# A change to a kernel

A Trainium2 kernel in raw Bass. Each change is traced through the code before it is run; then its result is given, and at the end why.

## The inputs

From the reference program:

~~~python
kernel_name = 'mk_prb_d1_jaxref_r8_3d9be5'
~~~

The reference program's inputs, by name, type and shape:

~~~text
L0_attn_x: float32 [16, 256, 128]
L0_attn_Wq: float32 [8, 8]
L0_attn_Wk: float32 [8, 8]
L0_attn_Wv: float32 [8, 8]
L0_ffn_gate_w: float32 [128, 16]
L0_ffn_gate_b: float32 [16]
L0_ffn_w1: float32 [16, 128, 176]
L0_ffn_b1: float32 [16, 176]
L0_ffn_w3: float32 [16, 128, 176]
L0_ffn_b3: float32 [16, 176]
L0_ffn_w2: float32 [16, 176, 128]
L0_ffn_b2: float32 [16, 128]
L0_ffn_sw1: float32 [128, 352]
L0_ffn_sb1: float32 [352]
L0_ffn_sw3: float32 [128, 352]
L0_ffn_sb3: float32 [352]
L0_ffn_sw2: float32 [352, 128]
L0_ffn_sb2: float32 [128]
~~~

## The kernel

This version passes the check below. Parts that the changes do not touch are left out, as marked.

~~~python
import concourse.bass as bass
from concourse import mybir
from contextlib import ExitStack
ALU = mybir.AluOpType
ACT = mybir.ActivationFunctionType
AX = mybir.AxisListType
F32 = mybir.dt.float32
F32R = mybir.dt.float32r
BF16 = mybir.dt.bfloat16
I32 = mybir.dt.int32
U32 = mybir.dt.uint32
P = 128
C, T = 16, 256
N = C * T
NT = N // P
GT = 4
NG = NT // GT
GW = GT * P
QT = 2 * GT
POOLED = (4, 5)
HT = NT // 2
H, D = 16, 8
NE, F = 16, 176
FH = F // 2
FP = 96
SP3 = 112
F2 = 2 * F
SF = 352
SCH = [(0, 128), (128, 128), (256, 96)]
NB = len(SCH)
NS = (2 * N + NE * (P - 1)) // P
UN = 20
FULL = 17
HELD = 4
EHELD = 8
NP = (NS + 1) // 2
UP_BANK = (0, 2)
X_BANK, AT_BANK, DN_BANK = (2, 5), 7, (6, 4)
ROW = P + 16
TOK, CWT = P + 1, P + 2
RS = N // P + 1
ND = NS - 2 * N // P
NSL = NE * RS + ND
NZ = NE + ND
CL, NC = 2, NT // 2
YX = 8
DONE = (HT, HT + 8, HT + 12, HT + 14, NT)
LV = len(DONE) + 1
TAIL = tuple((c, 2) for c in range(0, C - 2, 2)) + ((C - 2, 1), (C - 1, 1))
LOOP_ADDS = (0, 1, 2, 3, 4)
TAIL_PE = 5
TAIL_DVE = (6, 7, 8)
ADD_AT = tuple(range(64, 84))
COVER = tuple((2 * t * P + NE * (P - 1)) // P for t in DONE)
FETCH = {67: (0,), 69: (1,), 71: (2,), 73: (3,)}
FINAL = {6: 3, 7: 4, 8: 5}
LOOPED = 60
NW = 11
KEPT = 5
WP = P - 1
EARLY = ((2, 3), (5, 6))
EG = 7
G_BANK = (4, 7)
PACE_UP = {0: 4, 1: 5, 4: 6, 14: 8, 18: 9, 20: 10, 23: 11, 25: 12, 27: 13, 42: 16, 43: 17, 48: 18, 49: 19, 54: 20, 56: 21, 58: 22, 59: 23, 62: 24}
PACE_Y = {12: 1, 17: 2, 22: 3, 28: 4, 29: 5, 34: 6, 35: 7, 37: 8}
PACE_Z = {10: 1, 16: 2, 39: 4, 46: 5, 52: 6}
EPS = 1e-5
BIG = 3.0e38
WQ = NE * F2 // NW
NBIAS = NE * F2
K_ID, K_BLK, K_U, K_ONE = 0, 128, 256, 384
K_REV = 512
K_SLOT = K_REV + NE
K_EOFF = K_SLOT + 1
K_TOK = K_EOFF + NE
K_TOK2 = K_TOK + NT
K_PAD = K_TOK2 + NT
K_RND = K_PAD + NZ
K_STEP = K_RND + LV * NE
K_GW = K_STEP + LV * NE
K_GB = K_GW + NE
K_SB = K_GB + NE
K_HL = K_SB + 2 * NB
K_FIN = K_HL + NE
K_FINB = K_FIN + UN
KW = K_FINB + UN
WARM = 9
NY = 2 * N + NZ * P
class Chain:
    def __init__(self, eng, sem):
        self.eng, self.sem, self.base, self.n = eng, sem, 0, 0
    def did(self, ins):
        ins.then_inc(self.sem, 1)
        self.n += 1
    def sync(self, ins=None):
        if ins is not None:
            self.did(ins)
        self.eng.wait_ge(self.sem, self.base + self.n)
    def turn(self, start, it, per):
        self.base, self.n = start + it * per, 0
    def after(self, total):
        self.base, self.n = 0, total
def build(nc, d):
    ctx = ExitStack()
    with ctx:
        def sb(name, shape, dt=F32):
            return ctx.enter_context(nc.sbuf_tensor(name, shape, dt))
        def sem(name):
            return ctx.enter_context(nc.semaphore(name))
        xslot = nc.dram_tensor("xslot", (NSL * P, ROW), F32).ap()
        ydram = nc.dram_tensor("ydram", (NY, P), F32).ap()
        vdram = nc.dram_tensor("vdram", (1, C * P), F32).ap()
        bdram = nc.dram_tensor("bdram", (2, NBIAS), F32).ap()
        wdram = nc.dram_tensor("wdram", (1, NBIAS), F32).ap()
# ... lines 115 to 117 left out
        X = sb("X", [P, NT, P])
        XR = sb("XR", [P, NT, ROW])
        xnT = sb("xnT", [P, N])
        prod = sb("prod", [P, 2, GW])
        st = sb("st", [P, NT, 6])
        mv = sb("mv", [P, NT, 2])
        rstd = sb("rstd", [P, NT])
        eps = sb("eps", [P, 2])
        eob = sb("eob", [2, NE], BF16)
        fzb = sb("fzb", [P, NZ * ROW])
        fz = fzb[:]
        xsum = sb("xsum", [P, C])
        wbd = sb("wbd", [P, 3, P])
        mbd = sb("mbd", [P, P])
        sw13 = sb("sw13", [P, 2 * SF])
        sw1, sw3 = sw13[:, 0:SF], sw13[:, SF:2 * SF]
        sw2 = sb("sw2", [P, NB, P])
        gw, gb = kc[:, K_GW:K_GW + NE], kc[0:1, K_GB:K_GB + NE]
        sbc = kc[:, K_SB:K_SB + 2 * NB].rearrange("p (c k) -> p c k", k=2)
        fw = sb("fw", [P, NE * (F2 + 2 * P)])
        w13 = fw[:, 0:NE * F2]
        w2 = fw[0:FP, NE * F2:NE * (F2 + 2 * P)]
        braw = sb("braw", [P, NBIAS // P])
        wneg = sb("wneg", [P, NBIAS // P])
        bhi = sb("bhi", [P, NBIAS // P], F32R)
        blo = sb("blo", [P, NBIAS // P], F32R)
        w13h = sb("w13h", [P, NE * F2], F32R)
        w13l = sb("w13l", [P, NE * F2], F32R)
        rxh = sb("rxh", [P, 4, P], F32R)
        rxl = sb("rxl", [P, 4, P], F32R)
# ... lines 148 to 167 left out
        padr = sb("padr", [1, NE], I32)
        fin = sb("fin", [1, len(FINAL) * UN], I32)
        finf = sb("finf", [1, len(FINAL) * UN])
        sS = sb("sS", [P, 2, NB, GW])
        sG = w13l[:].bitcast(F32)[:, 0:2 * NB * GW].rearrange("p (b c w) -> p b c w", b=2, c=NB)
        vS = sb("vS", [C, P])
        def landing(c, w):
            flat, n = (XR[:].rearrange("p t r -> p (t r)"), c) if c < YX else (xnT, c - YX)
            return flat[:, n * 2 * CL * P:(n + w) * 2 * CL * P].rearrange("p (t k e) -> p t k e", k=2, e=P)
        RX = fw[:, 0:UN * ROW].rearrange("p (u r) -> p u r", r=ROW)
        prod_w = prod[:].rearrange("p b w -> p (b w)")
        sg = prod_w[:, 2 * P:2 * P + 4 * F].rearrange("p (b w) -> p b w", b=4)
        ra = sS[:, 0].rearrange("p c w -> p (c w)")[:, 0:4 * F].rearrange("p (b w) -> p b w", b=4)
        yb = fw[:, UN * ROW:UN * (ROW + P)].rearrange("p (u e) -> p u e", e=P)
        turned = sS[:, 1].rearrange("p c w -> p (c w)")[:, 0:8 * P]
        raT = turned[0:FH + 1].rearrange("p (b w) -> p b w", b=2)
        PS = ctx.enter_context(nc.psum_tensor("PS", [P, 8, 512], F32))
        MX, MX2, R1, R2, SUM, CW1, CW2 = range(7)
        ident = kc[:, K_ID:K_ID + P]
        rev_b = kc[:, K_REV:K_REV + NE].rearrange("p (a e) -> p a e", a=1).to_broadcast([P, HT, NE])
        def over_e(col):
            return col.rearrange("p (t a) -> p t a", a=1).to_broadcast([P, HT, NE])
        l_x = [sem(f"l_x{g}") for g in range(NG)]
        l_kc, l_ws, l_sw, l_s2, l_w2, l_b = (sem(n) for n in ("l_kc", "l_ws", "l_sw", "l_s2", "l_w2", "l_b"))
        cd, ca, cp = sem("cd"), sem("ca"), sem("cp")
        k_fz, k_bf, k_wbd, k_mbd, k_bh, k_bl, k_keep, k_warm = (sem(n) for n in ("k_fz", "k_bf", "k_wbd", "k_mbd", "k_bh", "k_bl", "k_keep", "k_warm"))
        d_bst, d_bup, d_fill, d_vs, d_vb = (sem(n) for n in ("d_bst", "d_bup", "d_fill", "d_vs", "d_vb"))
        s_var, s_std, s_rs, s_xn, s_xp, s_tp, s_xt = (sem(n) for n in ("s_var", "s_std", "s_rs", "s_xn", "s_xp", "s_tp", "s_xt"))
        s_gl, s_y, s_pr, s_m2 = (sem(n) for n in ("s_gl", "s_y", "s_pr", "s_m2"))
        s_lg, s_dl, s_ds, s_exg, s_exa, s_v, s_vs = (sem(n) for n in ("s_lg", "s_dl", "s_ds", "s_exg", "s_exa", "s_v", "s_vs"))
        s_cum, s_tot, s_rk, s_em, s_idx, s_cw, s_pad, s_sl, s_slt = (
            sem(n) for n in ("s_cum", "s_tot", "s_rk", "s_em", "s_idx", "s_cw", "s_pad", "s_sl", "s_slt"))
        s_up, s_sg, s_si, s_sm, s_z, s_za = (sem(n) for n in ("s_up", "s_sg", "s_si", "s_sm", "s_z", "s_za"))
        s_at, s_ax = sem("s_at"), sem("s_ax")
        k_s1, k_r1 = (sem(n) for n in ("k_s1", "k_r1"))
        d_sc = [[[sem(f"d_sc{k}{h}{q}") for q in range(2)] for h in range(2)] for k in range(2)]
        d_rx = [sem(f"d_rx{u}") for u in range(UN)]
        d_y = [sem(f"d_y{u}") for u in range(UN)]
        r_tp, r_xh, r_xl, r_up, r_sg, r_a, r_at, r_att, r_dn, r_y = (
            sem(n) for n in ("r_tp", "r_xh", "r_xl", "r_up", "r_sg", "r_a", "r_at", "r_att", "r_dn", "r_y"))
        d_yl = [sem(f"d_yl{i}") for i in range(len(TAIL))]
        d_o = sem("d_o")
        r_f, r_fs = sem("r_f"), sem("r_fs")
        s_fin, s_l1, s_l2 = sem("s_fin"), sem("s_l1"), sem("s_l2")
        p_gate = sem("p_gate")
        s_wh, s_wl = sem("s_wh"), sem("s_wl")
        l_wn, k_wn, d_wn, d_wb, d_wa = (sem(n) for n in ("l_wn", "k_wn", "d_wn", "d_wb", "d_wa"))
# ... lines 215 to 219 left out
        xs_v = xslot.rearrange("(s p) r -> s p r", p=P)
        def steps(run, between={}):
            for p in range(-1, NP + 2):
                if p in between:
                    between[p]()
                run(p)
        def has(p):
            return 0 <= p < NP
        def width(p):
            return min(2, NS - 2 * p)
        def ups(p, lo, hi):
            return PS[:, UP_BANK[p % 2]:UP_BANK[p % 2] + width(p), lo:hi]
        def x_bank(p):
            return PS[:, X_BANK[p > 0], 0:width(p) * P]
        block = ctx.enter_context(nc.Block(no_gpsimd_drain=True))
        @block.sync
        def _(sp):
            def load_x(g):
                sp.dma_start(X[:, g * GT:(g + 1) * GT, :].rearrange("p (c b) e -> p c (b e)", b=CL),
                             x_v[:, g * GT // CL:(g + 1) * GT // CL, :]).then_inc(l_x[g], 16)
            for g in range(2):
# ... lines 241 to 248 left out
            sp.dma_start(wbd[:].rearrange("p a b -> p (a b)"), d["wqk"]).then_inc(l_ws, 16)
            sp.dma_start(sw2[:, 0:2, :], d["sw2"][0:256, :].rearrange("(c p) n -> p c n", p=P)).then_inc(l_s2, 16)
            sp.dma_start(sw2[0:SP3, 2, :], d["sw2"][256:256 + SP3, :]).then_inc(l_s2, 16)
            sp.dma_start(braw[:], d["biases"]).then_inc(l_b, 16)
            sp.wait_ge(k_wn, 1)
            sp.dma_start(wdram.rearrange("a (p w) -> (a p) w", p=P), wneg[:]).then_inc(d_wn, 16)
            sp.wait_ge(k_fz, 2)
            fz_v = fz.rearrange("p (q r) -> p q r", r=ROW)
            sp.dma_start(xs_v[NE * RS:NSL].rearrange("s p r -> p s r"), fz_v[:, NE:NZ, :]).then_inc(d_fill, 16)
            sp.wait_ge(d_wn, 16)
            sp.dma_start(w13, wdram.to_broadcast([P, NBIAS])).then_inc(d_wb, 16)
            sp.dma_start(w2, d["w2"]).then_inc(l_w2, 16)
            sp.wait_ge(k_bl, 1)
            for k, part in enumerate((bhi, blo)):
                sp.dma_start(bdram[k].rearrange("(p w) -> p w", p=P), part[:].bitcast(F32)).then_inc(d_bst, 16)
            sp.wait_ge(s_vs, 1)
            sp.dma_start(vdram.rearrange("a (c e) -> (a c) e", c=C), vS[:]).then_inc(d_vs, 16)
            pad = sp.alloc_register("pad")
# ... lines 267 to 271 left out
            sp.wait_ge(d_vs, 16)
            sp.wait_ge(s_idx, 4)
            sp.wait_ge(s_cw, 4)
            sp.dma_start(Vb.rearrange("p c e -> p (c e)"), vdram.to_broadcast([P, C * P])).then_inc(d_vb, 16)
            sp.wait_ge(d_bst, 32)
            sp.wait_ge(d_fill, 16 + 16 * NE)
            sp.dma_start(w13h[WP:P, :].bitcast(F32), bdram[0:1, :]).then_inc(d_bup, 16)
            sp.wait_ge(s_sm, 2 * NB)
            sp.dma_start(w13l[WP:P, :].bitcast(F32), bdram[1:2, :]).then_inc(d_bup, 16)
            def scattered(h):
                for k in range(2):
                    for q in range(2):
                        sp.wait_ge(d_sc[k][h][q], 16 * QT)
            held = [sp.alloc_register(f"slot{v}") for v in range(HELD)]
            def load(j, u, used):
                at = slice(j, j + 1) if isinstance(j, int) else bass.ds(j, 1)
                sp.reg_load(held[u % HELD], emi[1:2, at])
                if used is not None:
# ... lines 290 to 306 left out
            def fetch(i):
                c, w = TAIL[i]
                sp.dma_start(landing(c, w), y_v[:, c * CL:(c + w) * CL, :, :]).then_inc(d_yl[i], 16)
# ... lines 310 to 324 left out
            def landed(i):
                for j in range(COVER[1], COVER[FINAL[i] - 1]):
                    sp.wait_ge(d_y[j % UN], last[i][j])
            def store_added(i):
                c, w = TAIL[i]
                sp.wait_ge(s_l2, 2 * LOOP_ADDS.index(i) + 2)
                sp.dma_start(out_v[:, c:c + w, :],
                             X[:, c * CL:(c + w) * CL, :].rearrange("p (c b) e -> p c (b e)", b=CL)).then_inc(d_o, 16)
# ... lines 333 to 349 left out
        def _(pool):
            ch = Chain(pool, cp)
            def gate():
                pool.sem_inc(p_gate, 1)
            ch.sync(pool.memset(keep, 1.0))
            pool.memset(keep[:, :, 0:1], 0.0).then_inc(k_keep, 1)
            pool.memset(fz, 0.0).then_inc(k_fz, 1)
            pool.memset(XR[:, :, CWT + 1:ROW], 0.0)
            pool.memset(XR[:, :, P:P + 1], 1.0)
            pool.wait_ge(l_wn, 16)
            pool.tensor_scalar(wneg[:], wneg[:], -1.0, None, ALU.mult).then_inc(k_wn, 1)
            pool.wait_ge(l_kc, 16)
            pool.tensor_copy(lbf[:], kc[:, K_U:K_U + P])
            pool.tensor_copy(eob[:], kc[0:2, K_HL:K_HL + NE])
            pool.tensor_copy(obf[:], kc[:, K_ONE:K_ONE + P]).then_inc(k_bf, 1)
            pool.wait_ge(k_fz, 1)
            pool.tensor_copy(fz.rearrange("p (s r) -> p s r", r=ROW)[:, :, TOK:TOK + 1].bitcast(I32),
                             kc[:, K_PAD:K_PAD + NZ].bitcast(I32).rearrange("p (s a) -> p s a", a=1)).then_inc(k_fz, 1)
            ch.did(pool.tensor_copy(XR[:, :, TOK:TOK + 1].bitcast(I32),
                                    kc[:, K_TOK:K_TOK + NT].bitcast(I32).rearrange("p (s a) -> p s a", a=1)))
            pool.tensor_copy(alt[:, :, 0:1].bitcast(I32),
                             kc[:, K_TOK2:K_TOK2 + NT].bitcast(I32).rearrange("p (s a) -> p s a", a=1)).then_inc(k_tok, 1)
            pool.wait_ge(l_ws, 16)
            pool.tensor_tensor(wbd[:], wbd[:], kc[:, K_BLK:K_BLK + P].rearrange("p (a b) -> p a b", a=1)
                               .to_broadcast([P, 3, P]), ALU.mult).then_inc(k_wbd, 1)
            for g in POOLED:
                pool.wait_ge(s_rs, g // 2 + 1)
                for t in range(g * GT, (g + 1) * GT):
                    ins = pool.tensor_scalar(XR[:, t, 0:P], X[:, t, :], mv[:, t, 0:1], rstd[:, t:t + 1],
                                             ALU.subtract, ALU.mult)
                ins.then_inc(s_xp, 1)
            pool.wait_ge(d_wb, 16)
            pool.dma_start(w13, d["w13"], accum_op=ALU.add, max_dma_last_dim=NBIAS).then_inc(d_wa, 16)
            ch.sync()
            n = 0
            for h in range(2):
                for k in range(2):
                    pool.wait_ge(s_idx, 2 * h + k + 1)
                    pool.wait_ge(s_cw, 2 * h + k + 1)
                    for q in range(2):
                        part = slice(h * HT + q * QT, h * HT + (q + 1) * QT)
                        if k == 1:
                            pool.wait_ge(s_alt, 2 * (2 * h + q) + 2)
                        for t in range(part.start, part.stop):
                            if n in PACE_UP:
                                pool.wait_ge(s_up, PACE_UP[n])
                            if n in PACE_Y:
                                pool.wait_ge(s_y, PACE_Y[n])
                            if n in PACE_Z:
                                pool.wait_ge(s_z, PACE_Z[n])
                            pool.indirect_dma_start(xslot, bass.IndirectOffsetOnAxis(ap=idx[:, k, t:t + 1], axis=0),
                                                    XR[:, t, :], None).then_inc(d_sc[k][h][q], 16)
                            n += 1
            for p in range(NP):
                pool.wait_ge(r_y, p + 1)
                for j in range(2 * p, 2 * p + width(p)):
                    v = j % UN
                    gate()
                    pool.indirect_dma_start(ydram, bass.IndirectOffsetOnAxis(ap=RX[:, v, TOK:TOK + 1].bitcast(I32), axis=0),
                                            yb[:, v, :], None).then_inc(d_y[v], 16)
        @block.vector
        def _(dve):
# ... lines 412 to 420 left out
            def invert(q):
                dve.wait_ge(s_std, q + 1)
                v = rstd[:, q * QT:(q + 1) * QT]
                dve.reciprocal(v, v).then_inc(s_rs, 1)
            def norm(g):
                dve.wait_ge(s_rs, g // 2 + 1)
                for t in range(g * GT, (g + 1) * GT):
                    ins = dve.tensor_scalar(XR[:, t, 0:P], X[:, t, :], mv[:, t, 0:1], rstd[:, t:t + 1],
                                            ALU.subtract, ALU.mult)
                ins.then_inc(s_xn, 1)
            def half(h):
                return slice(h * HT, (h + 1) * HT)
            def flat(v, h):
                return v[:, half(h)].rearrange("p t e -> p (t e)")
            def first(h):
                v = half(h)
                at = PS[:, G_BANK[h], 0:HT * NE].rearrange("p (t e) -> p t e", e=NE)
                dve.wait_ge(s_gl, (h + 1) * NG // 2)
                ch.sync(dve.tensor_reduce(sm[:, MX, v], at, AX.X, ALU.max))
                dve.tensor_tensor(lg[:, v], at, over_e(sm[:, MX, v]), ALU.subtract).then_inc(s_dl, 1)
                dve.wait_ge(s_dl, h + 1)
                ch.sync(dve.scalar_tensor_tensor(out=eq[:, v], in0=lg[:, v], scalar=0.0, in1=rev_b,
                                                 op0=ALU.is_equal, op1=ALU.mult))
                ch.sync(dve.tensor_reduce(sm[:, R1, v], eq[:, v], AX.X, ALU.max))
                ch.sync(dve.tensor_tensor(m1[:, v], over_e(sm[:, R1, v]), rev_b, ALU.is_equal))
                ch.sync(dve.scalar_tensor_tensor(out=flat(lg2, h), in0=flat(m1, h), scalar=-BIG, in1=flat(lg, h),
                                                 op0=ALU.mult, op1=ALU.add))
            def second(h):
                v = half(h)
                dve.tensor_reduce(sm[:, MX2, v], lg2[:, v], AX.X, ALU.max).then_inc(s_m2, 1)
                dve.wait_ge(s_m2, h + 1)
                ch.sync(dve.tensor_tensor(eq[:, v], lg2[:, v], over_e(sm[:, MX2, v]), ALU.is_equal))
                ch.sync(dve.tensor_tensor(eq[:, v], eq[:, v], rev_b, ALU.mult))
            def third(h):
                v = half(h)
                ch.sync(dve.tensor_reduce(sm[:, R2, v], eq[:, v], AX.X, ALU.max))
                ch.sync(dve.tensor_tensor(m2[:, v], over_e(sm[:, R2, v]), rev_b, ALU.is_equal))
                ch.sync(dve.tensor_tensor(mbf[:, h], m1[:, v].rearrange("p t e -> p e t"),
                                          m2[:, v].rearrange("p t e -> p e t"), ALU.add))
            def weigh(h):
                v = half(h)
                dve.wait_ge(s_exg, 2 * h + 2)
                ch.sync(dve.tensor_reduce(sm[:, SUM, v], ex[:, v], AX.X, ALU.add))
                dve.reciprocal(XR[:, v, CWT:CWT + 1], sm[:, SUM, v].rearrange("p (t a) -> p t a", a=1)).then_inc(s_cw, 1)
                dve.wait_ge(s_cw, 2 * h + 1)
                dve.tensor_tensor(alt[:, v, 1:2], sm[:, CW2, v].rearrange("p (t a) -> p t a", a=1),
                                  XR[:, v, CWT:CWT + 1], ALU.mult).then_inc(s_cw, 1)
            def rank(h):
                dve.wait_ge(k_keep, 1)
                dve.tensor_tensor_scan(cum[:, h].rearrange("p e t -> p (e t)"), keep.rearrange("p e t -> p (e t)"),
                                       mbf[:, h].rearrange("p e t -> p (e t)"), 0.0, ALU.mult, ALU.add).then_inc(s_cum, 1)
            def index(k, h):
                v = half(h)
# ... lines 474 to 477 left out
                ch.sync(dve.tensor_tensor(eq[:, v], PS[:, 4, h * HT * NE:(h + 1) * HT * NE].rearrange("p (e t) -> p t e", e=NE),
                                          m[:, v], ALU.mult))
                dve.tensor_reduce(idx[:, k, v], eq[:, v], AX.X, ALU.max).then_inc(s_idx, 1)
            dve.memset(eps[:], EPS).then_inc(k_warm, 1)
            dve.memset(prod[:, 0, 0:2 * P], 1.0).then_inc(k_warm, 1)
            dve.memset(sS[96:128, :, 2, :], 1.0).then_inc(k_s1, 1)
            stats(0)
            stats(1)
# ... lines 486 to 510 left out
            def slot_table():
# ... lines 512 to 514 left out
                dve.wait_ge(s_tot, 1)
                dve.tensor_tensor(padr[:], PS[0:1, 4, (LV - 1) * NE:LV * NE], kc[0:1, K_EOFF:K_EOFF + NE], ALU.add).then_inc(s_pad, 1)
                ch.sync(dve.tensor_tensor(ntl[:], PS[:, 4, 0:LV * NE], kc[:, K_RND:K_RND + LV * NE], ALU.add))
                ch.sync(dve.tensor_scalar(ntl[:], ntl[:], 7, None, ALU.arith_shift_right))
# ... lines 519 to 530 left out
                ch.sync(dve.tensor_scalar(slf[:, 0:1], slf[:, 0:1], float(NE - 1), None, ALU.min))
                dve.tensor_tensor(slf[:, 1:2], slf[:, 1:2], slot_no, ALU.add).then_inc(s_sl, 1)
            def final_waits():
                reach = se[0:1, 1, :].rearrange("p (k e) -> p k e", e=NE)[:, LV - len(FINAL):LV, NE - 1:NE].to_broadcast([1, len(FINAL), UN])
# ... lines 535 to 537 left out
                dve.scalar_tensor_tensor(out=fin[:].rearrange("p (k j) -> p k j", j=UN),
                                         in0=finf[:].rearrange("p (k j) -> p k j", j=UN), scalar=16.0, in1=base,
                                         op0=ALU.mult, op1=ALU.add).then_inc(s_fin, 1)
            def second_place(h, q):
                v = slice(h * HT + q * QT, h * HT + (q + 1) * QT)
                dve.wait_ge(k_tok, 1)
                dve.wait_ge(d_sc[0][h][q], 16 * QT)
                dve.tensor_copy(XR[:, v, TOK:TOK + 1].bitcast(I32), alt[:, v, 0:1].bitcast(I32)).then_inc(s_alt, 1)
                dve.wait_ge(s_cw, 2 * h + 2)
                dve.tensor_copy(XR[:, v, CWT:CWT + 1], alt[:, v, 1:2]).then_inc(s_alt, 1)
            def slots():
                dve.wait_ge(s_slt, 1)
                dve.tensor_copy(emi[:], PS[0:2, 4, LV * NE:LV * NE + NS]).then_inc(s_em, 1)
            def gated(g, b):
                for c, (_, m) in enumerate(SCH):
                    dve.wait_ge(s_si, g * NB + c + 1)
                    for w in (slice(0, GW // 2), slice(GW // 2, GW)):
                        ins = dve.tensor_tensor(sS[0:m, b, c, w], sS[0:m, b, c, w], sG[0:m, b, c, w], ALU.mult)
                    ins.then_inc(s_sm, 1)
            def gated_up(g, c):
                m, k, b = SCH[c][1], (c + g) % 2, g % 2
                dve.wait_ge(s_sg, g * NB + c + 2 * NB + 1)
                dve.scalar_tensor_tensor(out=sS[0:m, b, c, :], in0=PS[0:m, 2 + k, :], scalar=sbc[0:m, c, 1:2],
                                         in1=sS[0:m, b, c, :], op0=ALU.add, op1=ALU.mult).then_inc(s_sm, 1)
            def add_z(g):
                dve.wait_ge(s_z, g + 1)
                v = X[:, g * GT:(g + 1) * GT, :].rearrange("p t e -> p (t e)")
                dve.tensor_tensor(v, PS[:, 5 if g < 2 else 4, :], v, ALU.add).then_inc(s_za, 1)
            def attend_product(g, k):
                c = g * 2 + k
                prv = pr[:, c, :].rearrange("p (b h) -> p b h", b=2).rearrange(
                    "p b (h a) -> p b h a", a=1).to_broadcast([P, 2, H, D])
                vbv = Vb[:, c:c + 1, :].rearrange("p a (h e) -> p a h e", h=H).to_broadcast([P, 2, H, D])
                return dve.tensor_tensor(ap[:, k, :].rearrange("p (b h e) -> p b h e", b=2, h=H), prv, vbv, ALU.mult)
            def attend_part(n):
                c = n // 2
                if n % 2 == 0:
                    if c >= 2:
                        dve.wait_ge(s_ax, c - 1)
                    attend_product(c // 2, c % 2).then_inc(s_at, 1)
                else:
                    dve.wait_ge(s_at, c + 1)
                    dve.wait_ge(s_za, c // 2 + 1)
                    v = X[:, c * CL:(c + 1) * CL, :].rearrange("p t e -> p (t e)")
                    dve.tensor_tensor(v, ap[:, c % 2, :], v, ALU.add).then_inc(s_ax, 1)
            def score(g):
                dve.wait_ge(s_y, g + 1)
# ... lines 585 to 589 left out
            def tally(g):
                dve.wait_ge(s_pr, g + 1)
                ch.did(dve.tensor_reduce(sc[:, g * GT * H:(g + 1) * GT * H],
                                         prod[:, g % 2, :].rearrange("p (r d) -> p r d", d=D), AX.X, ALU.add))
# ... lines 594 to 605 left out
            def shares():
                dve.wait_ge(s_exa, 1)
                ch.sync(dve.tensor_reduce(mxa[:], pr.rearrange("p c r -> p r c"), AX.X, ALU.add))
                ch.sync(dve.reciprocal(mxa[:], mxa[:]))
                ch.sync(dve.tensor_tensor(pr, pr,
                                          mxa[:].rearrange("p (a r) -> p a r", a=1).to_broadcast([P, C, 2 * H]), ALU.mult))
                dve.wait_ge(d_vb, 16)
            gated(0, 0)
            first(1)
            add_z(0)
            second(1)
            gated(1, 1)
            weigh(1)
            gated_up(2, 0)
            third(1)
            gated_up(2, 1)
            rank(1)
            add_z(1)
            score(0)
            second_place(0, 0)
# ... lines 626 to 680 left out
            dve.wait_ge(s_wl, NW)
            def run(p):
                if has(p + 1):
                    q, w = 2 * ((p + 1) % 2), width(p + 1)
                    dve.wait_ge(r_xh, p + 2)
                    dve.tensor_tensor(rxl[:, q:q + w, :].rearrange("p b e -> p (b e)"), x_bank(p + 1),
                                      rxh[:, q:q + w, :].rearrange("p b e -> p (b e)").bitcast(F32), ALU.subtract).then_inc(r_xl, 1)
                if has(p):
                    q, w = 2 * (p % 2), width(p)
                    dve.wait_ge(r_sg, p + 1)
                    dve.tensor_tensor(ra[:, q:q + w, :], sg[:, q:q + w, :], ups(p, F, F2), ALU.mult).then_inc(r_a, 1)
                if has(p - 2):
                    w, v = width(p - 2), 2 * (p - 2) % UN
                    dve.wait_ge(r_dn, p - 1)
                    dve.tensor_tensor(yb[:, v:v + w, :], PS[:, DN_BANK[p % 2], 0:w * P].rearrange("p (b e) -> p b e", e=P),
                                      RX[:, v:v + w, CWT:CWT + 1].to_broadcast([P, w, P]), ALU.mult).then_inc(r_y, 1)
            def dense_six():
                add_z(6)
            def add_rows(n):
# ... lines 700 to 703 left out
                if k:
                    dve.wait_ge(s_l1, n // 2 + 1)
                else:
                    dve.wait_ge(d_yl[i], 16)
                dve.tensor_tensor(o, rows, o, ALU.add).then_inc(s_l2 if k else s_l1, 1)
            for p in range(-1, NP + 2):
                if p == 0:
                    dense_six()
                if p == 1:
                    second_place(1, 1)
                    add_z(7)
                    dve.memset(turned[64:96], 1.0).then_inc(k_r1, 1)
                run(p)
                if 2 <= p < 2 + C:
                    attend_part(2 * p - 4)
                    attend_part(2 * p - 3)
                for n, at in enumerate(ADD_AT):
                    if at // 2 == p:
                        add_rows(n)
            for n, i in enumerate(TAIL_DVE):
                c, w = TAIL[i]
                o = X[:, c * CL:(c + w) * CL, :]
                dve.wait_ge(d_yl[i], 16)
                dve.tensor_tensor(o, landing(c, w)[:, :, 0, :], o, ALU.add).then_inc(s_f1, 1)
                dve.wait_ge(s_f1, n + 1)
                dve.tensor_tensor(o, o, landing(c, w)[:, :, 1, :], ALU.add).then_inc(s_f2, 1)
        @block.scalar
        def _(act):
            def early(n):
                g, c = n // NB, n % NB
                m = SCH[c][1]
                act.wait_ge(s_up, n + 1)
                act.activation(sS[0:m, g, c, :], PS[0:m, EARLY[n % 2][0], :], ACT.Identity, bias=sbc[0:m, c, 0:1]).then_inc(s_sg, 1)
                act.activation(sG[0:m, g, c, :], PS[0:m, EARLY[n % 2][1], :], ACT.Identity, bias=sbc[0:m, c, 1:2]).then_inc(s_sg, 1)
            def silus(g):
                for c, (_, m) in enumerate(SCH):
                    act.wait_ge(s_sg, 2 * (g * NB + c) + 2)
                    act.activation(sS[0:m, g, c, :], sS[0:m, g, c, :], ACT.Silu).then_inc(s_si, 1)
            def shifted_exp(h):
                act.wait_ge(s_dl, h + 1)
                v = slice(h * HT, (h + 1) * HT)
                act.activation(ex[:, v, :].rearrange("p t e -> p (t e)"), lg[:, v, :].rearrange("p t e -> p (t e)"), ACT.Exp).then_inc(s_exg, 1)
            def deviation(q):
                act.wait_ge(s_var, 2 * q + 2)
                act.activation(rstd[:, q * QT:(q + 1) * QT], mv[:, q * QT:(q + 1) * QT, 1], ACT.Sqrt,
                               bias=eps[:, 0:1]).then_inc(s_std, 1)
            def copies(g):
                act.wait_ge(s_tp, g + 1)
                for k in range(2):
                    act.activation(xnT[:, g * GW + k * T:g * GW + (k + 1) * T], PS[:, g % 2, k * T:(k + 1) * T],
                                   ACT.Copy, accum_out=xsum[:, 2 * g + k:2 * g + k + 1]).then_inc(s_xt, 1)
            def second_exp(h):
                act.wait_ge(s_m2, h + 1)
                act.activation(sm[:, CW2, h * HT:(h + 1) * HT], sm[:, MX2, h * HT:(h + 1) * HT], ACT.Exp).then_inc(s_exg, 1)
            def gates(g, c):
                m, b = SCH[c][1], g % 2
                k = (c + g) % 2
                act.wait_ge(s_up, g * NB + c + 1)
                act.activation(sS[0:m, b, c, :], PS[0:m, k, :], ACT.Silu, bias=sbc[0:m, c, 0:1]).then_inc(s_sg, 1)
            def high(q):
                if q == 0:
                    act.wait_ge(d_wa, 16)
                cols = slice(q * WQ, (q + 1) * WQ)
                act.activation(w13h[0:WP, cols], w13[0:WP, cols], ACT.Copy).then_inc(s_wh, 1)
            act.wait_ge(k_warm, 1)
            act.activation(eps[:, 1:2], eps[:, 0:1], ACT.Sqrt)
# ... lines 770 to 787 left out
            act.wait_ge(l_b, 16)
            act.activation(bhi[:], braw[:], ACT.Copy).then_inc(k_bh, 1)
            silus(0)
            copies(6)
            copies(7)
            early(5)
            act.wait_ge(k_mbd, 1)
            act.activation(mbd[:], PS[:, 0, 0:P], ACT.Copy).then_inc(k_mbd, 1)
            act.wait_ge(s_v, 1)
            act.activation(vS[:], PS[0:C, 1, 0:P], ACT.Copy).then_inc(s_vs, 1)
            silus(1)
            shifted_exp(1)
            second_exp(1)
            act.wait_ge(s_z, 1)
            gates(2, 0)
            gates(2, 1)
            gates(2, 2)
            act.wait_ge(s_z, 2)
            gates(3, 0)
            high(0)
            gates(3, 1)
            high(1)
            gates(3, 2)
            high(2)
            high(3)
            act.wait_ge(s_z, 3)
            gates(4, 0)
            gates(4, 1)
            gates(4, 2)
            high(4)
            act.wait_ge(s_ds, 1)
            act.activation(pr.rearrange("p c r -> p (c r)"), sd[:].rearrange("p c r -> p (c r)"), ACT.Exp,
                           scale=float(P) ** -0.5).then_inc(s_exa, 1)
            act.wait_ge(s_z, 4)
            gates(5, 0)
            gates(5, 1)
            high(5)
            gates(5, 2)
            act.wait_ge(s_z, 5)
            gates(6, 0)
            high(6)
            high(7)
            gates(6, 1)
            gates(6, 2)
            high(8)
            act.wait_ge(s_z, 6)
            gates(7, 0)
            gates(7, 1)
            high(9)
            gates(7, 2)
            high(10)
            def run(p):
                if has(p + 1):
                    q, w = 2 * ((p + 1) % 2), width(p + 1)
                    act.wait_ge(r_tp, p + 2)
                    act.activation(rxh[:, q:q + w, :].rearrange("p b e -> p (b e)"), x_bank(p + 1),
                                   ACT.Copy).then_inc(r_xh, 1)
                if has(p):
                    q, w = 2 * (p % 2), width(p)
                    act.wait_ge(r_up, p + 1)
                    act.activation(sg[:, q:q + w, :], ups(p, 0, F), ACT.Silu).then_inc(r_sg, 1)
                if has(p - 1):
                    b, w = (p - 1) % 2, width(p - 1)
                    act.wait_ge(r_at, p)
                    if p == 1:
                        act.wait_ge(k_r1, 1)
                    act.activation(raT[0:FH, b, 0:2 * w * P], PS[0:FH, AT_BANK, 0:2 * w * P], ACT.Copy).then_inc(r_att, 1)
            steps(run)
            c, w = TAIL[TAIL_PE]
            act.wait_ge(r_f, 1)
            act.activation(X[:, c * CL:(c + w) * CL, :].rearrange("p t e -> p (t e)"), PS[:, 0, :], ACT.Copy).then_inc(r_fs, 1)
            act.wait_ge(r_fs, 1)
            act.dma_start(out_v[:, c:c + w, :],
                          X[:, c * CL:(c + w) * CL, :].rearrange("p (c b) e -> p c (b e)", b=CL)).then_inc(d_o, 16)
# ... lines 862 to 866 left out
        def _(pe):
# ... lines 868 to 877 left out
            def bias(h):
                pe.matmul(PS[:, G_BANK[h], 0:HT * NE].rearrange("p (t e) -> p t e", e=NE), kc[0:1, K_ONE:K_ONE + P],
                          gb.rearrange("p (a e) -> p a e", a=1).to_broadcast([1, HT, NE]), start=True, stop=False)
# ... lines 881 to 886 left out
            def rank(h):
                at = PS[:, 4, h * HT * NE:(h + 1) * HT * NE].rearrange("p (e t) -> p e t", e=NE)
                pe.wait_ge(k_bf, 1)
                pe.wait_ge(s_cum, h + 1)
                pe.matmul(at, lbf[:], mbf[:, h], start=True, stop=False)
                pe.matmul(at, obf[0:2, :], eob[:].rearrange("p (e a) -> p e a", a=1).to_broadcast([2, NE, HT]), start=False, stop=False)
                if h:
                    pe.matmul(at, obf[:], cum[:, 0, :, HT - 1:HT].to_broadcast([P, NE, HT]), start=False, stop=False)
                pe.matmul(at, obf[:], cum[:, h], start=False, stop=True).then_inc(s_rk, 1)
            def project(g):
                if g >= 2:
                    pe.wait_ge(s_pr, g - 1)
                for t in range(GT):
                    tile = g * GT + t
                    ins = pe.matmul(PS[:, 6 + g % 2, t * P:(t + 1) * P], xnT[:, tile * P:(tile + 1) * P], mbd[:],
                                    start=True, stop=True)
                ins.then_inc(s_y, 1)
            def up(g, c):
                f, m = SCH[c]
                k = (c + g) % 2
                if g == 2 and c < 2:
                    pe.wait_ge(s_sg, 4 * NB - 2)
                else:
                    pe.wait_ge(s_sm, g * NB + c - 1)
                xv = xnT[:, g * GW:(g + 1) * GW]
                pe.matmul(PS[0:m, k, :], sw1[:, f:f + m], xv, start=True, stop=True)
                pe.matmul(PS[0:m, 2 + k, :], sw3[:, f:f + m], xv, start=True, stop=True).then_inc(s_up, 1)
            def early(n):
                f, m = SCH[n % NB]
                if n >= 2:
                    pe.wait_ge(s_sg, 2 * n - 2)
                xv = xnT[:, (n // NB) * GW:(n // NB + 1) * GW]
                pe.matmul(PS[0:m, EARLY[n % 2][0], :], sw1[:, f:f + m], xv, start=True, stop=True)
                pe.matmul(PS[0:m, EARLY[n % 2][1], :], sw3[:, f:f + m], xv, start=True, stop=True).then_inc(s_up, 1)
            def down(g):
                b = g % 2
                pe.wait_ge(s_sm, g * NB + NB)
                if g == 2:
                    pe.wait_ge(s_em, 1)
                elif g:
                    pe.wait_ge(s_za, g)
                for t in range(GT):
                    zt = PS[:, 5 if g < 2 else 4, t * P:(t + 1) * P]
                    for c, (_, m) in enumerate(SCH):
                        k = m + (c == NB - 1)
                        ins = pe.matmul(zt, sS[0:k, b, c, t * P:(t + 1) * P], sw2[0:k, c, :], start=(c == 0), stop=(c == NB - 1))
                ins.then_inc(s_z, 1)
            pe.wait_ge(k_warm, 2)
            for _ in range(WARM):
                pe.matmul(PS[:, 3, 0:2 * P], prod[:, 0, 0:P], prod[:, 0, 0:2 * P], start=True, stop=True)
            pe.wait_ge(l_kc, 16)
            turn(0)
            bias(0)
# ... lines 940 to 963 left out
            pe.wait_ge(k_wbd, 1)
            pe.wait_ge(s_xt, 2 * NG)
            pe.matmul(PS[:, 0, 0:P], wbd[:, 0, :], wbd[:, 1, :], start=True, stop=True).then_inc(k_mbd, 1)
            pe.matmul(PS[0:C, 1, 0:P], xsum[:], wbd[:, 2, :], start=True, stop=True).then_inc(s_v, 1)
            pe.wait_ge(s_sg, 4 * NB)
            pe.wait_ge(k_s1, 1)
            pe.wait_ge(l_s2, 32)
            down(0)
            pe.wait_ge(k_mbd, 2)
            up(2, 0)
            project(0)
            pe.wait_ge(s_vs, 1)
            up(2, 1)
            down(1)
            pe.wait_ge(s_dl, 2)
            project(1)
            up(2, 2)
            rank(1)
            up(3, 0)
            pe.wait_ge(s_idx, 4)
            for k in range(LV):
                at = PS[:, 4, k * NE:(k + 1) * NE]
                ins = pe.matmul(at, obf[:], cum[:, 0, :, HT - 1], start=True, stop=(k < 2))
                if k >= 2:
# ... lines 988 to 994 left out
            pe.wait_ge(s_sl, 1)
            pe.matmul(PS[0:2, 4, LV * NE:LV * NE + NS], slf[:], ident[0:NS, 0:NS], start=True, stop=True).then_inc(s_slt, 1)
            project(4)
            up(4, 1)
            down(2)
            project(5)
            project(6)
            up(4, 2)
            project(7)
            down(3)
            up(5, 0)
            up(5, 1)
            down(4)
            up(5, 2)
            up(6, 0)
            down(5)
            up(6, 1)
            up(6, 2)
            up(7, 0)
            up(7, 1)
            up(7, 2)
            pe.wait_ge(s_sm, NG * NB - 1)
            held = [pe.alloc_register(f"expert{v}") for v in range(EHELD)]
            def read_expert(j):
                pe.reg_load(held[j % EHELD], emi[0:1, j:j + 1])
            value = {}
            def expert(j):
                value[j] = pe.snap(held[j % EHELD], min_val=0, max_val=NE - 1)
                return value[j]
            def run(p):
                if has(p + 1):
                    if has(p):
                        pe.wait_ge(r_xl, p + 1)
                    if p == 0:
                        pe.wait_ge(s_wl, NW)
                    for i in range(width(p + 1)):
                        j = 2 * (p + 1) + i
                        pe.wait_ge(d_rx[j % UN], 16 * (j // UN + 1))
                        ins = pe.transpose(x_bank(p + 1)[:, i * P:(i + 1) * P], RX[:, j % UN, 1:P + 1], ident)
                    ins.then_inc(r_tp, 1)
                if has(p):
                    q = 2 * (p % 2)
                    if p == 0:
                        pe.wait_ge(s_sm, NG * NB)
                        pe.wait_ge(d_bup, 32)
                        pe.wait_ge(l_w2, 16)
                    if not has(p + 1):
                        pe.wait_ge(r_xl, p + 1)
                    for i in range(width(p)):
                        e = expert(2 * p + i)
                        for k, (x, w) in enumerate(((rxh, w13h), (rxl, w13h), (rxh, w13l))):
                            ins = pe.matmul(PS[:, UP_BANK[p % 2] + i, 0:F2], x[:, q + i, :], w[:, bass.ds(e * F2, F2)],
                                            start=(k == 0), stop=(k == 2))
                    ins.then_inc(r_up, 1)
                    if has(p + 1):
                        for i in range(width(p + 1)):
                            read_expert(2 * (p + 1) + i)
                if has(p - 1):
                    q = 2 * ((p - 1) % 2)
                    pe.wait_ge(r_a, p)
                    if p == 1:
                        pe.wait_ge(s_pr, NG)
                    else:
                        pe.wait_ge(r_att, p - 1)
                    for i in range(width(p - 1)):
                        for k in range(2):
                            ins = pe.transpose(PS[0:FH, AT_BANK, (2 * i + k) * P:(2 * i + k + 1) * P],
                                               ra[:, q + i, k * FH:(k + 1) * FH], ident)
                    ins.then_inc(r_at, 1)
                if has(p - 2):
                    b = p % 2
                    if not has(p - 1):
                        pe.wait_ge(r_att, p - 1)
                    if p == 3:
                        pe.wait_ge(s_za, NG)
                    if p > 3:
                        pe.wait_ge(r_y, p - 3)
                    for i in range(width(p - 2)):
                        e = value.pop(2 * (p - 2) + i)
                        for k in range(2):
                            n = FH + 1 - k
                            ins = pe.matmul(PS[:, DN_BANK[b], i * P:(i + 1) * P], raT[0:n, b, (2 * i + k) * P:(2 * i + k + 1) * P],
                                            w2[0:n, bass.ds(e * 2 * P + k * P, P)], start=(k == 0), stop=(k == 1))
                    ins.then_inc(r_dn, 1)
            for j in range(width(0)):
                read_expert(j)
            steps(run, {0: lambda: down(6), 1: lambda: down(7)})
            pe.wait_ge(r_a, NP)
            c, w = TAIL[TAIL_PE]
            pe.wait_ge(d_yl[TAIL_PE], 16)
            at = PS[:, 0, :].rearrange("p (t e) -> p t e", e=P)
            pe.matmul(at, ident, X[:, c * CL:(c + w) * CL, :], start=True, stop=False)
            pe.matmul(at, ident, landing(c, w)[:, :, 0, :], start=False, stop=False)
            pe.matmul(at, ident, landing(c, w)[:, :, 1, :], start=False, stop=True).then_inc(r_f, 1)
def constants():
    import numpy as np
# ... lines 1091 to 1111 left out
def arrays_of(inp):
# ... lines 1113 to 1117 left out
    w2 = np.zeros((FP, NE, 2, P), np.float32)
# ... lines 1119 to 1127 left out
    sw2 = np.zeros((256 + SP3, P), np.float32)
    sw2[0:SF] = a[f + "sw2"]
    sw2[SF] = a[f + "sb2"]
    r = {
        "x": a["L0_attn_x"].reshape(N, P),
        "kc": kc,
        "wqk": np.concatenate([np.tile(a["L0_attn_Wq"], (H, H)), np.tile(a["L0_attn_Wk"], (H, H)),
                               np.tile(a["L0_attn_Wv"].T, (H, H))], axis=1),
# ... lines 1136 to 1141 left out
def program(nc, arrays):
    d = {n: nc.dram_tensor(f"in_{n}", v.shape, mybir.dt.from_np(v.dtype), kind="ExternalInput").ap()
         for n, v in arrays.items()}
    d["out"] = nc.dram_tensor("out_0", (N, P), F32, kind="ExternalOutput").ap()
    build(nc, d)
# ... lines 1147 to 1155 left out
~~~

## The check

Each version is built for the chip and then run in the instruction-level simulator with its race detector on. The run must end, and the outputs must be finite and agree with the reference within bounds. A version can fail by a data race, a semaphore race, a deadlock, NaN or inf, wrong values, a read of memory that it has not written, or a refusal by the build. The simulator fills memory that was never written with NaN and refuses most reads of bytes that still belong to an earlier tile.

## Change 1, to the kernel above

~~~diff
--- before.py
+++ after.py
@@ -124,8 +124,9 @@
         rstd = sb("rstd", [P, NT])
         eps = sb("eps", [P, 2])
         eob = sb("eob", [2, NE], BF16)
-        fzb = sb("fzb", [P, NZ * ROW])
-        fz = fzb[:]
+        w2b = sb("w2b", [P, max(NZ * ROW, NE * 2 * P)])
+        fz = w2b[:, 0:NZ * ROW]
+        w2 = w2b[0:FP, 0:NE * 2 * P]
         xsum = sb("xsum", [P, C])
         wbd = sb("wbd", [P, 3, P])
         mbd = sb("mbd", [P, P])
@@ -134,9 +135,8 @@
         sw2 = sb("sw2", [P, NB, P])
         gw, gb = kc[:, K_GW:K_GW + NE], kc[0:1, K_GB:K_GB + NE]
         sbc = kc[:, K_SB:K_SB + 2 * NB].rearrange("p (c k) -> p c k", k=2)
-        fw = sb("fw", [P, NE * (F2 + 2 * P)])
+        fw = sb("fw", [P, NE * F2])
         w13 = fw[:, 0:NE * F2]
-        w2 = fw[0:FP, NE * F2:NE * (F2 + 2 * P)]
         braw = sb("braw", [P, NBIAS // P])
         wneg = sb("wneg", [P, NBIAS // P])
         bhi = sb("bhi", [P, NBIAS // P], F32R)
@@ -171,6 +171,7 @@
         sS = sb("sS", [P, 2, NB, GW])
         sG = w13l[:].bitcast(F32)[:, 0:2 * NB * GW].rearrange("p (b c w) -> p b c w", b=2, c=NB)
         vS = sb("vS", [C, P])
+        zT = sb("zT", [P, 2, GW])
         def landing(c, w):
             flat, n = (XR[:].rearrange("p t r -> p (t r)"), c) if c < YX else (xnT, c - YX)
             return flat[:, n * 2 * CL * P:(n + w) * 2 * CL * P].rearrange("p (t k e) -> p t k e", k=2, e=P)
@@ -197,7 +198,7 @@
         s_lg, s_dl, s_ds, s_exg, s_exa, s_v, s_vs = (sem(n) for n in ("s_lg", "s_dl", "s_ds", "s_exg", "s_exa", "s_v", "s_vs"))
         s_cum, s_tot, s_rk, s_em, s_idx, s_cw, s_pad, s_sl, s_slt = (
             sem(n) for n in ("s_cum", "s_tot", "s_rk", "s_em", "s_idx", "s_cw", "s_pad", "s_sl", "s_slt"))
-        s_up, s_sg, s_si, s_sm, s_z, s_za = (sem(n) for n in ("s_up", "s_sg", "s_si", "s_sm", "s_z", "s_za"))
+        s_up, s_sg, s_si, s_sm, s_z, s_zc, s_zt, s_za = (sem(n) for n in ("s_up", "s_sg", "s_si", "s_sm", "s_z", "s_zc", "s_zt", "s_za"))
         s_at, s_ax = sem("s_at"), sem("s_ax")
         k_s1, k_r1 = (sem(n) for n in ("k_s1", "k_r1"))
         d_sc = [[[sem(f"d_sc{k}{h}{q}") for q in range(2)] for h in range(2)] for k in range(2)]
@@ -231,6 +232,8 @@
             return PS[:, UP_BANK[p % 2]:UP_BANK[p % 2] + width(p), lo:hi]
         def x_bank(p):
             return PS[:, X_BANK[p > 0], 0:width(p) * P]
+        def z_bank(g):
+            return 5 if g < 2 else 4 if g < NG - 1 else 6
         block = ctx.enter_context(nc.Block(no_gpsimd_drain=True))
         @block.sync
         def _(sp):
@@ -257,7 +260,6 @@
             sp.dma_start(xs_v[NE * RS:NSL].rearrange("s p r -> p s r"), fz_v[:, NE:NZ, :]).then_inc(d_fill, 16)
             sp.wait_ge(d_wn, 16)
             sp.dma_start(w13, wdram.to_broadcast([P, NBIAS])).then_inc(d_wb, 16)
-            sp.dma_start(w2, d["w2"]).then_inc(l_w2, 16)
             sp.wait_ge(k_bl, 1)
             for k, part in enumerate((bhi, blo)):
                 sp.dma_start(bdram[k].rearrange("(p w) -> p w", p=P), part[:].bitcast(F32)).then_inc(d_bst, 16)
@@ -275,6 +277,7 @@
             sp.dma_start(Vb.rearrange("p c e -> p (c e)"), vdram.to_broadcast([P, C * P])).then_inc(d_vb, 16)
             sp.wait_ge(d_bst, 32)
             sp.wait_ge(d_fill, 16 + 16 * NE)
+            sp.dma_start(w2, d["w2"]).then_inc(l_w2, 16)
             sp.dma_start(w13h[WP:P, :].bitcast(F32), bdram[0:1, :]).then_inc(d_bup, 16)
             sp.wait_ge(s_sm, 2 * NB)
             sp.dma_start(w13l[WP:P, :].bitcast(F32), bdram[1:2, :]).then_inc(d_bup, 16)
@@ -560,9 +563,9 @@
                 dve.scalar_tensor_tensor(out=sS[0:m, b, c, :], in0=PS[0:m, 2 + k, :], scalar=sbc[0:m, c, 1:2],
                                          in1=sS[0:m, b, c, :], op0=ALU.add, op1=ALU.mult).then_inc(s_sm, 1)
             def add_z(g):
-                dve.wait_ge(s_z, g + 1)
+                dve.wait_ge(s_zt, g + 1)
                 v = X[:, g * GT:(g + 1) * GT, :].rearrange("p t e -> p (t e)")
-                dve.tensor_tensor(v, PS[:, 5 if g < 2 else 4, :], v, ALU.add).then_inc(s_za, 1)
+                dve.tensor_tensor(v, PS[:, z_bank(g), :], v, ALU.add).then_inc(s_za, 1)
             def attend_product(g, k):
                 c = g * 2 + k
                 prv = pr[:, c, :].rearrange("p (b h) -> p b h", b=2).rearrange(
@@ -708,11 +711,14 @@
                 dve.tensor_tensor(o, rows, o, ALU.add).then_inc(s_l2 if k else s_l1, 1)
             for p in range(-1, NP + 2):
                 if p == 0:
-                    dense_six()
+                    dve.wait_ge(s_z, NG - 1)
                 if p == 1:
                     second_place(1, 1)
+                    dense_six()
+                    dve.wait_ge(s_z, NG)
+                    dve.memset(turned[64:96], 1.0).then_inc(k_r1, 1)
+                if p == 2:
                     add_z(7)
-                    dve.memset(turned[64:96], 1.0).then_inc(k_r1, 1)
                 run(p)
                 if 2 <= p < 2 + C:
                     attend_part(2 * p - 4)
@@ -760,6 +766,9 @@
                 k = (c + g) % 2
                 act.wait_ge(s_up, g * NB + c + 1)
                 act.activation(sS[0:m, b, c, :], PS[0:m, k, :], ACT.Silu, bias=sbc[0:m, c, 0:1]).then_inc(s_sg, 1)
+            def z_copy(g):
+                act.wait_ge(s_z, g + 1)
+                act.activation(zT[:, g % 2, :], PS[:, z_bank(g), :], ACT.Copy).then_inc(s_zc, 1)
             def high(q):
                 if q == 0:
                     act.wait_ge(d_wa, 16)
@@ -798,11 +807,11 @@
             silus(1)
             shifted_exp(1)
             second_exp(1)
-            act.wait_ge(s_z, 1)
+            z_copy(0)
             gates(2, 0)
             gates(2, 1)
+            z_copy(1)
             gates(2, 2)
-            act.wait_ge(s_z, 2)
             gates(3, 0)
             high(0)
             gates(3, 1)
@@ -810,7 +819,7 @@
             gates(3, 2)
             high(2)
             high(3)
-            act.wait_ge(s_z, 3)
+            z_copy(2)
             gates(4, 0)
             gates(4, 1)
             gates(4, 2)
@@ -818,19 +827,19 @@
             act.wait_ge(s_ds, 1)
             act.activation(pr.rearrange("p c r -> p (c r)"), sd[:].rearrange("p c r -> p (c r)"), ACT.Exp,
                            scale=float(P) ** -0.5).then_inc(s_exa, 1)
-            act.wait_ge(s_z, 4)
+            z_copy(3)
             gates(5, 0)
             gates(5, 1)
             high(5)
+            z_copy(4)
             gates(5, 2)
-            act.wait_ge(s_z, 5)
             gates(6, 0)
             high(6)
             high(7)
+            z_copy(5)
             gates(6, 1)
             gates(6, 2)
             high(8)
-            act.wait_ge(s_z, 6)
             gates(7, 0)
             gates(7, 1)
             high(9)
@@ -852,7 +861,7 @@
                     if p == 1:
                         act.wait_ge(k_r1, 1)
                     act.activation(raT[0:FH, b, 0:2 * w * P], PS[0:FH, AT_BANK, 0:2 * w * P], ACT.Copy).then_inc(r_att, 1)
-            steps(run)
+            steps(run, {0: lambda: z_copy(6), 1: lambda: z_copy(7)})
             c, w = TAIL[TAIL_PE]
             act.wait_ge(r_f, 1)
             act.activation(X[:, c * CL:(c + w) * CL, :].rearrange("p t e -> p (t e)"), PS[:, 0, :], ACT.Copy).then_inc(r_fs, 1)
@@ -923,14 +932,17 @@
                 pe.wait_ge(s_sm, g * NB + NB)
                 if g == 2:
                     pe.wait_ge(s_em, 1)
-                elif g:
+                elif g and g < NG - 1:
                     pe.wait_ge(s_za, g)
+                for c, (_, m) in enumerate(SCH):
+                    k = m + (c == NB - 1)
+                    ins = pe.matmul(PS[:, z_bank(g), :], sw2[0:k, c, :], sS[0:k, b, c, :], start=(c == 0), stop=(c == NB - 1))
+                ins.then_inc(s_z, 1)
+            def back(g):
+                pe.wait_ge(s_zc, g + 1)
                 for t in range(GT):
-                    zt = PS[:, 5 if g < 2 else 4, t * P:(t + 1) * P]
-                    for c, (_, m) in enumerate(SCH):
-                        k = m + (c == NB - 1)
-                        ins = pe.matmul(zt, sS[0:k, b, c, t * P:(t + 1) * P], sw2[0:k, c, :], start=(c == 0), stop=(c == NB - 1))
-                ins.then_inc(s_z, 1)
+                    ins = pe.transpose(PS[:, z_bank(g), t * P:(t + 1) * P], zT[:, g % 2, t * P:(t + 1) * P], ident)
+                ins.then_inc(s_zt, 1)
             pe.wait_ge(k_warm, 2)
             for _ in range(WARM):
                 pe.matmul(PS[:, 3, 0:2 * P], prod[:, 0, 0:P], prod[:, 0, 0:2 * P], start=True, stop=True)
@@ -971,6 +983,7 @@
             down(0)
             pe.wait_ge(k_mbd, 2)
             up(2, 0)
+            back(0)
             project(0)
             pe.wait_ge(s_vs, 1)
             up(2, 1)
@@ -978,6 +991,7 @@
             pe.wait_ge(s_dl, 2)
             project(1)
             up(2, 2)
+            back(1)
             rank(1)
             up(3, 0)
             pe.wait_ge(s_idx, 4)
@@ -1000,15 +1014,19 @@
             project(5)
             project(6)
             up(4, 2)
+            back(2)
             project(7)
             down(3)
             up(5, 0)
+            back(3)
             up(5, 1)
             down(4)
             up(5, 2)
+            back(4)
             up(6, 0)
             down(5)
             up(6, 1)
+            back(5)
             up(6, 2)
             up(7, 0)
             up(7, 1)
@@ -1065,7 +1083,7 @@
                     b = p % 2
                     if not has(p - 1):
                         pe.wait_ge(r_att, p - 1)
-                    if p == 3:
+                    if p == 2:
                         pe.wait_ge(s_za, NG)
                     if p > 3:
                         pe.wait_ge(r_y, p - 3)
@@ -1078,7 +1096,10 @@
                     ins.then_inc(r_dn, 1)
             for j in range(width(0)):
                 read_expert(j)
-            steps(run, {0: lambda: down(6), 1: lambda: down(7)})
+            def last_two():
+                down(7)
+                back(6)
+            steps(run, {0: lambda: down(6), 1: last_two, 2: lambda: back(7)})
             pe.wait_ge(r_a, NP)
             c, w = TAIL[TAIL_PE]
             pe.wait_ge(d_yl[TAIL_PE], 16)
~~~

### Trace

1. The diff, hunk by hunk.
 - fzb becomes w2b, sized max(NZ*ROW, NE*2*P). fz and w2 are now views of the same bytes.
 - fw shrinks to NE*F2 columns. w13, RX and yb stay views of it.
 - New SBUF tensor zT [P, 2, GW]; new semaphores s_zc and s_zt.
 - z_bank(g): 5 for g 0..1, 4 for g 2..6, 6 for g 7.
 - SP: the load of w2 moves behind the d_fill wait.
 - DVE: add_z waits on s_zt instead of s_z. In the last loop add_z(6) moves to p=1 and add_z(7) to p=2, with bare s_z waits at p=0 and p=1.
 - ACT: new z_copy(g), PSUM to zT, incrementing s_zc. It replaces the bare s_z waits; z_copy(6) and z_copy(7) sit in the loop at p=0 and p=1.
 - PE: down(g) swaps its operands, with output [e, token]; new back(g) transposes zT into the same bank and increments s_zt. down(7) drops its s_za wait. The s_za NG wait moves from p=3 to p=2. back calls are placed among the up calls.

2. Sizes. N=4096, NS=(8192+16*127)//128=79, ND=15, NZ=31. fz needs 31*144=4464 columns and w2 needs 16*256=4096, so w2b holds 4464, as fzb did. fw loses 4096 columns (16 KiB) and zT adds 1024 (4 KiB). RX and yb end at 20*272=5440, inside 5632. Space falls overall.

3. Does the w2 load overwrite fz while a fill reads it? The load is issued after `sp.wait_ge(d_fill, 16 + 16 * NE)`. One fill of 16 is printed; the NE others fall in left-out lines, but the full count, 272, covers all of them. The Trainium skill's DMA page says that only the full increment of a transfer means its data has landed. The Pool writes of fz precede those fills by `sp.wait_ge(k_fz, 2)`. PE waits `l_w2, 16` before the loop reads w2. That is ordered.

4. Shapes of down: `pe.matmul(PS[:, z_bank(g), :], sw2[0:k, c, :], sS[0:k, b, c, :])`. The stationary operand is [k,128], the moving one [k,512], and the output [128,512] fp32 is one bank. k is 128, 128, 97, where row 96 of chunk 2 is the ones row and `sw2[SF]` holds the bias. The result is z transposed; back(g) turns each 128x128 block upright through ident, and add_z reads [token, e]. The values are right.

5. zT reuse: z_copy(g+2) rewrites the half that back(g) reads. z_copy(2) waits s_z>=3, from down(2), which PE issues after back(0). The Trainium skill's TensorE page states that matmuls complete in program order, so back(0) has finished. The last pair: z_copy(7) waits for down(7), issued after back(5). No race there.

6. First trip, by hand, across three engines.
 DVE's printed order is `gated(0, 0)`, `first(1)`, `add_z(0)`, `second(1)`, `gated(1, 1)`, and the diff does not move it.
 ACT's order is `silus(1)`, `shifted_exp(1)`, `second_exp(1)`, `z_copy(0)`, `gates(2, 0)`.
 PE's order is `down(0)`, `pe.wait_ge(k_mbd, 2)`, `up(2, 0)`, `back(0)`, `project(0)`.
 Question: can add_z(0) be released? It needs s_zt>=1, and the only increment of s_zt is in back. The first call, back(0), waits `s_zc, 1`. The only increment of s_zc is in z_copy, and the first call in ACT's order is z_copy(0).

7. Following z_copy(0): ACT runs its stream in order, so `second_exp(1)` must pass first. It waits `act.wait_ge(s_m2, h + 1)` with h=1, so s_m2>=2. s_m2 is raised by `dve.tensor_reduce(sm[:, MX2, v], ...).then_inc(s_m2, 1)` inside second(h), once per half. second(0) gives 1. second(1) gives 2, and it stands on DVE directly after add_z(0).

8. Are there other ways round? Before the change add_z(0) waited s_z>=1, met by down(0), which needs nothing from second_exp(1). Now the chain is DVE add_z(0) -> s_zt 1 -> PE back(0) -> s_zc 1 -> ACT z_copy(0) -> behind second_exp(1) -> s_m2 2 -> DVE second(1) -> behind add_z(0). The calls first(1), add_z(0), second(1) are adjacent printed lines, and so are second_exp(1) and z_copy(0). shifted_exp(1) itself passes, because s_dl reaches 2 inside first(1). A left-out line could break the cycle only by another s_m2 increment. Lines 486 to 510 and 594 to 605 are hidden and presumably hold second(0); a second increment there would upset the wait `s_m2, h + 1` within second itself. The printed lines close the cycle.

9. Remaining places. z_bank(7) puts down(7)'s output in bank 6, last used by project(6) and read by score(6). down(7) waits s_sm>=24, whose last increment follows gates(7,2) on ACT. That comes after ACT's `s_ds, 1` wait, which depends on the score work. shift_scores is left out, though the Exp over all of sd needs every group.

10. The loop tail. The turned memset follows `dve.wait_ge(s_z, NG)`, so down(7) has finished reading sS half 1. ra writes at p=0 follow s_z>=7, so down(6) has read half 0. At p=2 PE's `s_za, NG` stands before the first write into DN bank 6; add_z(7) at DVE p=2 needs back(7), which PE issues at the start of p=2 ahead of that wait. ACT's z_copy(7) at p=1 needs down(7) from PE's p=1. This part turns without a cycle.

11. Weighing. Step 6 to 8 gives a wait cycle that every schedule meets, since it rests on in-order streams and unsatisfied counts. It comes before any output is stored. No race was found ahead of it. The forecast is that DVE, PE and ACT stop around add_z(0), back(0) and second_exp(1), and the run deadlocks.

Verdict before the run: it deadlocks (chance of passing: 3 in 100).

### Result

The version deadlocked.

~~~text
DeadlockException: Deadlock detected!
simulate(): machine quiescent with 45 timeline(s) still parked — deadlock:
  core 0 I-1358: parked on SemWait { wait: SyncWait { sync_type: semaphore, id: 138, ant_name: Some("s_y"), wait_mode: sem_ge_imm, wait_value: Some(1), wait_reg: None }, receive_overhead_ns: 8 }
  core 0 I-2095: parked on SemWait { wait: SyncWait { sync_type: semaphore, id: 163, ant_name: Some("s_zt"), wait_mode: sem_ge_imm, wait_value: Some(1), wait_reg: None }, receive_overhead_ns: 7 }
  core 0 I-2772: parked on SemWait { wait: SyncWait { sync_type: semaphore, id: 140, ant_name: Some("s_m2"), wait_mode: sem_ge_imm, wait_value: Some(2), wait_reg: None }, receive_overhead_ns: 8 }
[cut]
~~~

## Trying a fix

Steps 6 to 8 found it. I-2095 is DVE's `add_z(0)` waiting `s_zt` 1; I-2772 is ACT's `second_exp(1)` waiting `s_m2` 2; I-1358's `s_y` 1 waits behind `back(0)`. The other parked timelines are cut. `z_copy(0)` must precede `second_exp(1)`; printed later copies show no such cycle.

~~~diff
--- before.py
+++ after.py
@@ -806,7 +806,7 @@
             act.activation(vS[:], PS[0:C, 1, 0:P], ACT.Copy).then_inc(s_vs, 1)
             silus(1)
+            z_copy(0)
             shifted_exp(1)
             second_exp(1)
-            z_copy(0)
             gates(2, 0)
             gates(2, 1)
~~~

`z_copy(0)` now needs only `down(0)`, which rests on `gated(0, 0)` and so on `silus(0)`, earlier on ACT. Then `back(0)` releases `add_z(0)`, and `second(1)` raises `s_m2` to 2. Counts and space stay unchanged. The printed path through `add_z(1)` and the loop's last two groups turn. The risk is the left-out DVE order of groups 2 to 5: one of their adds may stand before work that its copy or `back` awaits. Chance of passing: 66 in 100.

The patched version deadlocked.

~~~text
DeadlockException: Deadlock detected!
simulate(): machine quiescent with 52 timeline(s) still parked — deadlock:
  core 0 I-1453: parked on SemWait { wait: SyncWait { sync_type: semaphore, id: 138, ant_name: Some("s_y"), wait_mode: sem_ge_imm, wait_value: Some(8), wait_reg: None }, receive_overhead_ns: 8 }
  core 0 I-221: parked on SemWait { wait: SyncWait { sync_type: semaphore, id: 243, ant_name: Some("s_wh"), wait_mode: sem_ge_imm, wait_value: Some(5), wait_reg: None }, receive_overhead_ns: 0 }
  core 0 I-2225: parked on SemWait { wait: SyncWait { sync_type: semaphore, id: 163, ant_name: Some("s_zt"), wait_mode: sem_ge_imm, wait_value: Some(3), wait_reg: None }, receive_overhead_ns: 7 }
  core 0 I-2227: parked on DeviceAcquire { device: Engine { engine: DVE, component: WAIT_STAGE }, role: OTHER, parts: DeviceParts { mask: 65535, mode: 0 } }
[cut]
~~~

### A second try, on top of the first

The first fault is gone; one it hid shows. I-2225, on DVE, waits `s_zt` 3, so `add_z(2)` stands without `back(2)`. I-1453 is Pool's `PACE_Y` wait for `s_y` 8; its earlier wait for 7 passed, so PE finished `project(6)` and lacks `project(7)`. Between them `up(4, 2)` waits `s_sm` 13, raised by `gated_up(4, 0)`, likely behind `add_z(2)` on DVE. I-221's `s_wh` 5 needs `high(4)`, behind `gates(4, 2)`, which needs `up(4, 2)`. The rest is cut. The change set `back(2)` after that `up`. A repair can give each `back` before the next count it may hold up. `back(3)` stands behind `up(5, 0)` (14), `back(4)` behind `up(5, 2)` (16), and `z_copy(3)` behind `s_ds`; all move. `up(6, 1)` needs 18, which `down(5)` already had.

~~~diff
--- before.py
+++ after.py
@@ -825,8 +825,8 @@
             gates(4, 2)
             high(4)
+            z_copy(3)
             act.wait_ge(s_ds, 1)
             act.activation(pr.rearrange("p c r -> p (c r)"), sd[:].rearrange("p c r -> p (c r)"), ACT.Exp,
                            scale=float(P) ** -0.5).then_inc(s_exa, 1)
-            z_copy(3)
             gates(5, 0)
             gates(5, 1)
@@ -1014,14 +1014,14 @@
             project(5)
             project(6)
+            back(2)
             up(4, 2)
-            back(2)
             project(7)
             down(3)
+            back(3)
             up(5, 0)
-            back(3)
             up(5, 1)
             down(4)
+            back(4)
             up(5, 2)
-            back(4)
             up(6, 0)
             down(5)
~~~

`z_copy(2)` needs only `down(2)`, so `back(2)` can free `add_z(2)` and then `up(4, 2)`. `z_copy(3)` follows gates whose `up` calls precede `down(3)`; `gates(5, 0)` still follows its `s_z` 4 wait. `back(4)` needs `gates(5, 1)`, whose `up` precedes `down(4)`. Counts and space stay. The remaining risk is a left-out `add_z(4)` ahead of the work that raises `s_ds`, or a race that the deadlocks hid. Chance of passing: 77 in 100.

The patched version passed the check.

The passing run confirms that the last patch ends the deadlock in the simulator; the patched version was not run on a chip. `z_copy(0)` and `back(2)` answer the two deadlocks. The moves of `back(3)`, `back(4)` and `z_copy(3)` guess at left-out DVE order, were not tested alone and may be more order than needed. The moves of `back(3)` and `back(4)` also hold `up(5, 0)` and `up(5, 2)` behind those calls.

## Why change 1 failed

A stream stops at an unmet wait, and nothing later on it can supply a count; the code gives `s_zt` and `s_zc` no source but `back` and `z_copy`. Before the change `add_z` waited only `s_z`, which `down` raises without a copy on ACT in between, so the place of `add_z(0)` ahead of `second(1)` was safe.

The second fault has the same rule, on PE: a `back` call must not stand behind an `up` call whose `s_sm` count DVE raises only after the matching `add_z`. That the left-out DVE lines have this order for `add_z(2)` is likely, not printed.

A chip would hang too (not run), as the Trainium skill's page on hangs lists an unsatisfiable set of semaphore waits as a cause.

The trace in hindsight. The forecast was right. Steps 6 to 8 decided it. Step 8 rested on left-out lines, "presumably hold second(0)"; the parked wait for 2 settles that no hidden increment met it. The trace did not look at `back(2)` behind `up(4, 2)`, where the next run likely stopped. Step 3 rested on hidden fills and step 9 on the left-out `shift_scores`; the failing runs did not settle them, and the patched version passed with those parts unchanged. Step 10, "turns without a cycle", was not reached by the first run, but the patched version passed with that part unchanged too. In step 2, 79, 31, 4464 and 5440 recount correctly, as does 272 in step 3.

To carry over. When a change puts a round trip through another engine in front of an existing wait, list what stands before each new link on that engine's stream, and check that none of it needs, directly or through another engine, an increment that the waiting engine issues later. Do this for every group, since curing the first cycle can uncover the next.
